# A change to a kernel

A Trainium2 kernel in raw Bass. Each change is traced through the code before it is run; then its result is given, and at the end why.

## The inputs

The reference program's inputs, by name, type and shape:

~~~text
L0_attn_query: float32 [1, 2048, 128]
L0_attn_gain: float32 []
L0_attn_w_q: float32 [128, 128]
L0_attn_w_k: float32 [128, 128]
L0_attn_w_v: float32 [128, 128]
L0_attn_w_o: float32 [128, 128]
L0_ffn_W_r: float32 [128, 128]
L0_ffn_W_k: float32 [128, 128]
L0_ffn_W_v: float32 [128, 128]
L0_ffn_mu_r: float32 [128]
L0_ffn_mu_k: float32 [128]
L1_attn_W1: float32 [128, 128]
L1_attn_b1: float32 [128]
L1_attn_W2: float32 [128, 16]
L1_attn_b2: float32 [16]
L1_attn_W3: float32 [128, 16]
L1_attn_b3: float32 [16]
L1_attn_Wl1: float32 [128, 128]
L1_attn_bl1: float32 [128]
L1_attn_Wl2: float32 [128, 128]
L1_attn_bl2: float32 [128]
L1_attn_Wf1: float32 [256, 128]
L1_attn_bf1: float32 [128]
L1_attn_Wf2: float32 [128, 128]
L1_attn_bf2: float32 [128]
L1_attn_state_init: float32 [1, 128, 16]
L1_attn_A: float32 [128, 16]
L1_ffn_w1_w: float32 [512, 128]
L1_ffn_w1_s: float32 [512]
L1_ffn_w2_w: float32 [512, 128]
L1_ffn_w2_s: float32 [512]
L1_ffn_h1_w: float32 [512, 512]
L1_ffn_h1_s: float32 [512]
L1_ffn_h2_w: float32 [512, 512]
L1_ffn_h2_s: float32 [512]
L1_ffn_w3_w: float32 [128, 512]
L1_ffn_w3_s: float32 [128]
~~~

## The kernel

This version passes the check below. Parts that the changes do not touch are left out, as marked.

~~~python
from contextlib import ExitStack
import numpy as np
import concourse.bass as bass
from concourse import mybir
F32 = mybir.dt.float32
F32R = mybir.dt.float32r
ALU = mybir.AluOpType
ACT = mybir.ActivationFunctionType
AX = mybir.AxisListType
P = 128
CH = 512
HEADS = 16
HD = P // HEADS
NS = 16
GN = 2
NG = NS // GN
# ... lines 17 to 19 left out
MU_R, MU_K, BL1, BL2, BF1, BF2, B1, S3, S1, S2, SH1, SH2, B23 = 0, 1, 2, 3, 4, 5, 6, 7, 8, 12, 16, 20, 24
A_COL = 25
GAIN_COL = A_COL + NS
NSMALL = GAIN_COL + 1
def build(nc, t, out):
    x_d = t["x"]
    out_d = out.rearrange("a (n p) c -> (a p) n c", p=P)
    T = x_d.shape[1]
    NCH = T // CH
    NT = T // P
    TPC = CH // P
    HID = t["w_mlp"].shape[2]
    KH = HID // P
# ... lines 33 to 35 left out
    with ctx:
        def sb(name, shape, dt=F32):
            return ctx.enter_context(nc.sbuf_tensor(name, shape, dt))
        def sem(name):
            return ctx.enter_context(nc.semaphore(name))
        ps = ctx.enter_context(nc.psum_tensor("ps", [P, 8, CH], F32))
        ident = sb("ident", [P, P])
        ones = sb("ones", [P, P])
        centre = sb("centre", [P, P])
        centre_r = sb("centre_r", [P, P], F32R)
        ones_n = sb("ones_n", [32, P])
        res_centre = sb("res_centre", [P, P])
        mask = sb("mask", [P, P])
        vec = sb("vec", [P, NSMALL])
# ... lines 50 to 68 left out
        w1 = sb("w1", [P, 7, 2, P], F32R)
        h0T = sb("h0T", [96, P])
        h0hi = sb("h0hi", [96, P], F32R)
        eps_ln = sb("eps_ln", [P, 1])
        h0sel = sb("h0sel", [96, NS, P], F32R)
        amin = sb("amin", [P, NS])
        amax = sb("amax", [P, NS])
        nfill = 3 + 2 * KH
        NFILL = (nfill + 3) // 4
        LOW_SPANS = ((0, 4), (4, 6), (6, 8), (8, 10), (10, 11))
        NLOW = len(LOW_SPANS)
        wf = sb("wf", [P, nfill, 2, HID], F32R)
        ss = sb("ss", [P, NCH * 2, 2, 2, HEADS])
        qkrec = sb("qkrec", [P, NCH * 2, 2, HEADS])
        stats = sb("stats", [P, 2, TPC, 6])
# ... lines 84 to 93 stand in the diff
        sq = bdl[:, :].rearrange("p (n c) -> p n c", c=CH)
        w1raw = bdl[:, T // 2:T // 2 + 7 * P].rearrange("p (w c) -> p w c", c=P)
        FILL = T // HID
        staged = [b[:, :].rearrange("p (f c) -> p f c", c=HID) for b in (bs1, bs3, bx2)]
# ... lines 98 to 107 stand in the diff
        ld_x = [sem(f"ld_x{c}") for c in range(NCH)]
        ld_f = [sem(f"ld_f{j}") for j in range(NFILL)]
        ld_wa, ld_vec, ld_w0, ld_w1, ld_h0, stored = [
            sem(n) for n in ("ld_wa", "ld_vec", "ld_w0", "ld_w1", "ld_h0", "stored")]
        pads, ident_ok, mask_ok, consts = [sem(n) for n in ("pads", "ident_ok", "mask_ok", "consts")]
        wnorm_ok, wo_step, ws_ok, wT_mm, wqk_hi, wqk_lo, woT_ok = [
            sem(n) for n in ("wnorm_ok", "wo_step", "ws_ok", "wT_mm", "wqk_hi",
                             "wqk_lo", "woT_ok")]
        mu1_ok, w0f_ok, w0_hi, w0_lo, w1_hi, w1_lo = [
            sem(n) for n in ("mu1_ok", "w0f_ok", "w0_hi", "w0_lo", "w1_hi", "w1_lo")]
        h0f_ok, h0sel_ok, a_ok = [
            sem(n) for n in ("h0f_ok", "h0sel_ok", "a_ok")]
        fill_hi0, fill_hi, fill_lo = [sem(n) for n in ("fill_hi0", "fill_hi", "fill_lo")]
        x_hi, x_lo, qk_mm, sq_ok, k_ok, ss_ok, nrm_ok, nrm_step, qn_ok = [
            sem(n) for n in ("x_hi", "x_lo", "qk_mm", "sq_ok", "k_ok", "ss_ok", "nrm_ok", "nrm_step", "qn_ok")]
        sc_mm, sm_ok, smax_ok, exp_ok, srec_ok, prob_ok, u_mm, u_ok, m_mm, mix_ok = [
            sem(n) for n in ("sc_mm", "sm_ok", "smax_ok", "exp_ok", "srec_ok", "prob_ok", "u_mm", "u_ok", "m_mm",
                             "mix_ok")]
        y1_mm, y1_sq, y1_var, y1_ln, y1_rs, x1_ok, x1_hi = [
            sem(n) for n in ("y1_mm", "y1_sq", "y1_var", "y1_ln", "y1_rs", "x1_ok", "x1_hi")]
        rk_mm, th_ok, relu_ok, k2_ok, k2_hi, v_mm, p_ok, y2_ok, y2_mm, y2_sq, y2_var, y2_ln, y2_rs = [
            sem(n) for n in ("rk_mm", "th_ok", "relu_ok", "k2_ok", "k2_hi", "v_mm", "p_ok", "y2_ok", "y2_mm", "y2_sq",
# ... lines 130 to 145 stand in the diff
        mlp_mm, m_act, m_full, m_hi, m_lo_p, m_lo_v = [
            sem(n) for n in ("mlp_mm", "mlp_act", "mlp_full", "mlp_hi", "mlp_lo_pool", "mlp_lo_dve")]
        o_mm, o_y, o_T, o_st, o_stat, o_mv, o_sd, o_rs, o_ok = [
            sem(n) for n in ("o_mm", "o_y", "o_T", "o_st", "o_stat", "o_mv", "o_sd", "o_rs", "o_ok")]
        def cs(c):
            return slice(c * CH, (c + 1) * CH)
        def full(b):
            return b.bitcast(F32)
        def mm3(dst, w, xs, start=True, stop=True):
            nc.tensor.matmul(dst, w[0], xs[0], start=start, stop=False)
            nc.tensor.matmul(dst, w[0], xs[1], start=False, stop=False)
            return nc.tensor.matmul(dst, w[1], xs[0], start=False, stop=stop)
        def pair(w, *i):
            return w[(slice(None), *i, 0)], w[(slice(None), *i, 1)]
        def parts(b, c, shift=0):
            s = slice(c * CH + shift, (c + 1) * CH + shift)
            return b[:, 0, s], b[:, 1, s]
# ... lines 163 to 169 stand in the diff
            i = e // NG
            return slice(2 * i * CH, 2 * (i + 1) * CH)
        NE = NG * NCH // 2
        NORM_GROUPS = ((0, NCH), (NCH, NCH + 2), (NCH + 2, 2 * NCH))
# ... lines 174 to 180 stand in the diff
            if stage == 0:
                return (PAIR + 2 * KH) * i + 2 * (k * KH + o)
            return (PAIR + 2 * KH) * i + 4 * KH + (2 * (stage - 1) + k) * KH + o
        def low_on_dve(n):
            return n % PAIR >= 2 * KH and n % 2 == 1
        def wait_low(eng, n):
            on_dve = sum(low_on_dve(j) for j in range(n + 1))
# ... lines 188 to 190 left out
        def wait_bank(pe, b):
            if b >= RING:
                i, r = divmod(b - RING, PAIR + 2 * KH)
                if r >= 4 * KH:
                    pe.wait_ge(m_act, PAIR * i + r - 2 * KH + 1)
                elif r % 2:
                    pe.wait_ge(m_full, 2 * KH * i + r // 2 + 1)
# ... lines 198 to 201 left out
        def _(sp):
            sp.dma_start(wa[:, :, :], t["w_attn"]).then_inc(ld_wa, 16)
            sp.dma_start(vec[:, :], t["small"]).then_inc(ld_vec, 16)
            for c in range(NCH):
                sp.dma_start(bx2[:, cs(c)], x_d[:, cs(c)]).then_inc(ld_x[c], 16)
# ... lines 207 to 221 left out
        def _(pool):
# ... lines 223 to 234 left out
            def fill_low(f):
                src = staged[f // FILL][:, f % FILL, :]
                g.tensor_tensor(wf[:, f, 1, :], src, full(wf[:, f, 0, :]), ALU.subtract).then_inc(fill_lo, 1)
# ... lines 238 to 255 left out
            for f in range(*fill_span(1)):
                fill_low(f)
            pool.wait_ge(fill_hi, 2)
            for f in range(*fill_span(2)):
                fill_low(f)
            pool.wait_ge(mask_ok, 2)
            pool.wait_ge(h0f_ok, 3)
# ... lines 263 to 279 stand in the diff
                if r:
                    pool.wait_ge(e_vp, r)
                g.tensor_scalar(zmax, bdl[:, pair_tokens(e)], amax[:, n:n + 1], 0.0, ALU.mult,
# ... lines 283 to 289 stand in the diff
                    pool.wait_ge(e_t, GN * e + j + 1)
                    g.tensor_tensor(vbuf[e % NB][:, j, :], vbuf[e % NB][:, j, :], zmax, ALU.add).then_inc(e_vp, 1)
# ... lines 292 to 300 stand in the diff
                        for o in range(KH):
                            n = mtile(i, stage, k, o)
                            if low_on_dve(n):
                                continue
                            pool.wait_ge(m_hi, n + 1)
                            sl = slot[(2 * stage + k) % 3]
                            g.tensor_tensor(sl[:, 1, o, :], hbuf[k][:, o, :], full(sl[:, 0, o, :]),
                                            ALU.subtract).then_inc(m_lo_p, 1)
        @block.scalar
        def _(act):
# ... lines 311 to 313 left out
            for i in range(4):
                a.activation(bxt[:, i * P:(i + 1) * P], wa[:, i, :], ACT.Square, accum_out=wss[:, i:i + 1]).then_inc(wnorm_ok, 1)
# ... lines 316 to 321 left out
            def head_sd(h):
                g0, g1 = NORM_GROUPS[h]
                act.wait_ge(ss_ok, g1)
                a.activation(ss[:, g0:g1], ss[:, g0:g1], ACT.Sqrt, scale=1.0 / HD).then_inc(nrm_ok, 1)
            for p in range(2 * NCH):
# ... lines 327 to 329 left out
                a.activation(sq[:, p % 2, :], ps[:, p, :], ACT.Square).then_inc(sq_ok, 1)
# ... lines 331 to 355 left out
            def rstds(var_sem, ln_sem, rs_sem, buf, bank, chunks=range(NCH)):
                for c in chunks:
                    act.wait_ge(var_sem, c + 1)
                    a.activation(buf[:, cs(c)], ps[:, bank + c, :], ACT.Ln, bias=eps_ln[:, :]).then_inc(ln_sem, 1)
                    act.wait_ge(ln_sem, c + 1)
                    a.activation(buf[:, cs(c)], buf[:, cs(c)], ACT.Exp, scale=-0.5).then_inc(rs_sem, 1)
            def square_and_norm(mm_sem, sq_sem, var_sem, ln_sem, rs_sem):
                def square(c):
                    act.wait_ge(mm_sem, c + 1)
                    a.activation(bs1[:, cs(c)], ps[:, 4 + c, :], ACT.Square).then_inc(sq_sem, 1)
                square(0)
                for c in range(NCH):
                    if c + 1 < NCH:
                        square(c + 1)
                    rstds(var_sem, ln_sem, rs_sem, bs2, 0, [c])
            act.wait_ge(fill_lo, FILL)
            square_and_norm(y1_mm, y1_sq, y1_var, y1_ln, y1_rs)
            for c in range(NCH):
                act.wait_ge(rk_mm, c + 1)
                act.wait_ge(y1_var, c + 1)
                a.activation(bs1[:, cs(c)], ps[:, c, :], ACT.Tanh, scale=0.5).then_inc(th_ok, 1)
                a.activation(bs2[:, cs(c)], ps[:, 4 + c, :], ACT.Relu).then_inc(relu_ok, 1)
# ... lines 378 to 380 left out
                a.activation(bs3[:, cs(c)], bs2[:, cs(c)], ACT.Square).then_inc(k2_ok, 1)
# ... lines 382 to 384 left out
            for c in range(NCH):
                act.wait_ge(l1_mm, c + 1)
                a.activation(bs1[:, cs(c)], ps[:, 4 + c, :], ACT.Relu, bias=vec[:, BL1:BL1 + 1]).then_inc(l1_ok, 1)
            for c in range(NCH):
                act.wait_ge(l2_mm, c + 1)
                a.activation(bs3[:, cs(c)], ps[:, c, :], ACT.Tanh, bias=vec[:, BL2:BL2 + 1]).then_inc(l2_ok, 1)
            act.preload_act_table_set(LN_EXP)
            for c in range(NCH):
                act.wait_ge(f1_mm, c + 1)
                a.activation(bs1[:, cs(c)], ps[:, 4 + c, :], ACT.Relu, bias=vec[:, BF1:BF1 + 1]).then_inc(f1_ok, 1)
# ... lines 395 to 425 stand in the diff
                    a.activation(vbuf[e % NB][:, j, :], bdl[:, pair_tokens(e)], ACT.Exp,
                                 scale=amin[:, n:n + 1]).then_inc(e_t, 1)
            def state_da(e):
                on_pool = sum(v_on_pool(h, j) for h in range(e + 1) for j in range(GN))
                act.wait_ge(e_v, (e + 1) * GN - on_pool)
# ... lines 431 to 452 stand in the diff
            for i in range(NCH // 2):
                for stage, s in ((0, S1), (1, SH1), (2, SH2)):
                    for k in range(2):
                        for o in range(KH):
                            n = mtile(i, stage, k, o)
# ... lines 458 to 464 stand in the diff
                        norm_sd(i - 1, 0)
                        norm_sd(i - 1, 1)
            act.preload_act_table(ACT.Sqrt)
            norm_sd(NCH // 2 - 1, 0)
            norm_sd(NCH // 2 - 1, 1)
        @block.vector
        def _(dve):
            v = nc.vector
            v.memset(ones[:, :], 1.0 / P).then_inc(o_ok, 1)
            dve.wait_ge(o_ok, 1)
            v.memset(ones_n[:, :], 1.0).then_inc(consts, 1)
            v.memset(full(x1r[:, :, 0:2]), 0.0).then_inc(consts, 1)
            v.memset(eps_ln[:, :], EPS_LN).then_inc(consts, 1)
            dve.wait_ge(ident_ok, 1)
            v.tensor_scalar(centre[:, :], ident[:, :], 1.0 / P, None, ALU.subtract).then_inc(consts, 1)
            dve.wait_ge(consts, 4)
            v.tensor_copy(centre_r[:, :], centre[:, :]).then_inc(consts, 1)
            v.tensor_scalar(res_centre[:, :], centre[:, :], float(res_gain), None, ALU.mult).then_inc(consts, 1)
            def x_high(c):
                dve.wait_ge(ld_x[c], 16)
                v.tensor_copy(xr[:, 0, cs(c)], bx2[:, cs(c)]).then_inc(x_hi, 1)
            def x_low(c):
                dve.wait_ge(x_hi, c + 1)
                v.tensor_tensor(xr[:, 1, cs(c)], bx2[:, cs(c)], full(xr[:, 0, cs(c)]), ALU.subtract).then_inc(x_lo, 1)
            dve.wait_ge(wnorm_ok, 5)
            v.tensor_scalar(wnorm[:, :], wnorm[:, :], float(np.sqrt(P) * EPS_MP), None, ALU.add).then_inc(wnorm_ok, 1)
# ... lines 491 to 494 left out
            v.tensor_scalar(wnorm[:, :], wnorm[:, :], gain, None, ALU.mult).then_inc(wnorm_ok, 1)
            dve.wait_ge(wnorm_ok, 8)
            for i in range(4):
                v.tensor_scalar(wa[:, i, :], wa[:, i, :], wnorm[:, i:i + 1], None, ALU.mult).then_inc(ws_ok, 1)
# ... lines 499 to 582 left out
            def split(full_sem, hi_sem, lo_sem, full_buf, dst, c):
                hi, lo = dst(c)
                dve.wait_ge(full_sem, c + 1)
                v.tensor_copy(hi, full_buf[:, cs(c)]).then_inc(hi_sem, 1)
                dve.wait_ge(hi_sem, c + 1)
                v.tensor_tensor(lo, full_buf[:, cs(c)], full(hi), ALU.subtract).then_inc(lo_sem, 1)
            for c in range(NCH):
                dve.wait_ge(y1_rs, c + 1)
                v.tensor_tensor(bx1[:, cs(c)], ps[:, 4 + c, :], bs2[:, cs(c)], ALU.mult).then_inc(x1_ok, 1)
                split(x1_ok, x1_hi, x1_lo, bx1, lambda c: parts(x1r, c, 2), c)
            def gate(c):
                dve.wait_ge(v_mm, c + 1)
                dve.wait_ge(th_ok, c + 1)
                v.scalar_tensor_tensor(bs1[:, cs(c)], bs1[:, cs(c)], 1.0, ps[:, c, :], ALU.add,
                                       ALU.mult).then_inc(p_ok, 1)
                dve.wait_ge(p_ok, c + 1)
                wait_split(dve, k2_lo, c)
                v.scalar_tensor_tensor(bs3[:, cs(c)], bs1[:, cs(c)], 0.5, bx1[:, cs(c)], ALU.mult,
                                       ALU.add).then_inc(y2_ok, 1)
# ... lines 602 to 608 left out
            lows_max(NLOW - 1)
            gate(NCH - 1)
            dve.wait_ge(fill_lo, nfill)
            for c in range(NCH):
                dve.wait_ge(y2_rs, c + 1)
                v.tensor_tensor(bx2[:, cs(c)], ps[:, 4 + c, :], bs2[:, cs(c)], ALU.mult).then_inc(x2_ok, 1)
                split(x2_ok, x2_hi, x2_lo, bx2, lambda c: parts(xr, c), c)
            for c in range(NCH):
                split(l1_ok, l1_hi, l1_lo, bs1, lambda c: parts(tr, c), c)
            for c in range(NCH):
                split(l2_ok, l2_hi, l2_lo, bs3, lambda c: parts(lr, c), c)
            for c in range(NCH):
                split(f1_ok, f1_hi, f1_lo, bs1, lambda c: parts(tr, c), c)
# ... lines 622 to 685 stand in the diff
                    gate_tile(0)
                for o in range(KH):
                    n = mtile(i, stage, k, o)
                    sl = slot[(2 * stage + k) % 3]
                    if stage == 0:
                        if o + 1 < KH:
                            gate_tile(o + 1)
                        dve.wait_ge(m_full, 2 * KH * i + k * KH + o + 1)
                    else:
                        dve.wait_ge(m_act, n + 1)
                    v.tensor_copy(sl[:, 0, o, :], hbuf[k][:, o, :]).then_inc(m_hi, 1)
                    if low_on_dve(n):
                        dve.wait_ge(m_hi, n + 1)
                        v.tensor_tensor(sl[:, 1, o, :], hbuf[k][:, o, :], full(sl[:, 0, o, :]),
# ... lines 700 to 710 stand in the diff
                me, mo, m2e, m2o = [stats[:, k, :, j] for j in (1, 4, 2, 5)]
                v.tensor_tensor(mv[:, k, :, 0], me, mo, ALU.add).then_inc(o_stat, 1)
                v.tensor_tensor(mdif[:, k, :], me, mo, ALU.subtract).then_inc(o_stat, 1)
                v.tensor_tensor(mv[:, k, :, 1], m2e, m2o, ALU.add).then_inc(o_stat, 1)
                dve.wait_ge(o_stat, (2 * i + k) * 5 + 2)
                v.tensor_tensor(mdif[:, k, :], mdif[:, k, :], mdif[:, k, :], ALU.mult).then_inc(o_stat, 1)
                dve.wait_ge(o_stat, (2 * i + k) * 5 + 1)
                v.tensor_scalar(mv[:, k, :, 0], mv[:, k, :, 0], 0.5, None, ALU.mult).then_inc(o_stat, 1)
                dve.wait_ge(o_stat, (2 * i + k) * 5 + 4)
                v.scalar_tensor_tensor(mv[:, k, :, 1], mdif[:, k, :], P / 4.0, mv[:, k, :, 1], ALU.mult,
                                       ALU.add).then_inc(o_mv, 1)
            def normalise(i, k):
                dve.wait_ge(o_sd, 2 * i + k + 1)
# ... lines 724 to 730 stand in the diff
                                    ALU.mult).then_inc(o_ok, 1)
            for i in range(NCH // 2):
                for stage in range(3):
                    for k in range(2):
                        mlp_tiles(i, stage, k)
                        if i > 0 and stage == 0:
                            residual(i - 1, k)
                    if i > 0 and stage == 0:
# ... lines 739 to 742 left out
            last = NCH // 2 - 1
            residual(last, 0)
            residual(last, 1)
# ... lines 746 to 750 left out
        def _(pe):
# ... lines 752 to 754 left out
            for i in range(3):
                last = m.transpose(ps[:, 7, i * P:(i + 1) * P], wa[:, i, :], ident[:, :])
            last.then_inc(wT_mm, 1)
            pe.wait_ge(wqk_lo, 1)
            for p in range(2 * NCH):
# ... lines 760 to 762 left out
                for h in range(2):
                    tok = slice((2 * p + h) * P, (2 * p + h + 1) * P)
                    last = mm3(ps[:, p, h * 2 * P:(h + 1) * 2 * P], (xr[:, 0, tok], xr[:, 1, tok]),
                               (wqk[:, 0, :], wqk[:, 1, :]))
                last.then_inc(qk_mm, 1)
            for n in range(NT):
# ... lines 769 to 771 left out
                last = m.matmul(ps[:, 0, 0:P], q_sb[:, n, :], k_sb[:, n, :], start=(n == 0), stop=(n == NT - 1))
# ... lines 773 to 794 left out
            def rk(c):
                wait_split(pe, x1_lo, c)
                for bank, w in ((c, 0), (4 + c, 2)):
                    mm3(ps[:, bank, :], pair(w0, w), parts(x1r, c, 2), stop=False)
                    last = mm3(ps[:, bank, :], pair(w0, w + 1), parts(x1r, c, 1), start=False)
# ... lines 800 to 825 left out
            for c in range(NCH):
                wait_split(pe, x2_lo, c)
                mm3(ps[:, 4 + c, :], pair(w1, 0), parts(xr, c)).then_inc(l1_mm, 1)
            for c in range(NCH):
                wait_split(pe, l1_lo, c)
                mm3(ps[:, c, :], pair(w1, 1), parts(tr, c)).then_inc(l2_mm, 1)
            for c in range(NCH):
                mm3(ps[:, 4 + c, :], pair(w1, 2), parts(xr, c), stop=False)
                wait_split(pe, l2_lo, c)
                mm3(ps[:, 4 + c, :], pair(w1, 3), parts(lr, c), start=False).then_inc(f1_mm, 1)
            for c in range(NCH):
                wait_split(pe, f1_lo, c)
# ... lines 838 to 856 stand in the diff
                        last = m.matmul(ps[:, 2 * j + k, :], h0sel[:, n, :], tr[0:96, 0, cs(2 * (e // NG) + k)],
# ... lines 858 to 867 stand in the diff
                if e == NE - 1:
                    pe.wait_ge(e_add_last, 1)
# ... lines 870 to 917 stand in the diff
                for o in tiles:
                    b = mbank(i, stage, k, o)
                    wait_bank(pe, b)
# ... lines 921 to 927 stand in the diff
            def output(low_weights, i, k):
# ... lines 929 to 949 stand in the diff
                        hidden(low_weights, i, 1, 0, range(2))
                        token_major(i - 1, 0)
                        token_major(i - 1, 1)
                        hidden(low_weights, i, 1, 0, range(2, KH))
                    else:
                        hidden(low_weights, i, 1, 0, range(KH))
                    hidden(low_weights, i, 1, 1, range(KH))
                    for k in range(2):
                        hidden(low_weights, i, 2, k, range(KH))
                for k in range(2):
                    output(low_weights, NCH // 2 - 1, k)
                for k in range(2):
                    token_major(NCH // 2 - 1, k)
            pe.wait_ge(low_flag, 1)
            has_low = pe.value_load(low_any[0:1, 0:1].bitcast(mybir.dt.int32))
# ... lines 965 to 1026 left out
~~~

## The check

Each version is built for the chip and then run in the instruction-level simulator with its race detector on. The run must end, and the outputs must be finite and agree with the reference within bounds. A version can fail by a data race, a semaphore race, a deadlock, NaN or inf, wrong values, a read of memory that it has not written, or a refusal by the build. The simulator fills memory that was never written with NaN and refuses most reads of bytes that still belong to an earlier tile. The race detector takes semaphore waits and drains, with what follows from them, as order. Queue order serves between TensorE's matmuls and transposes, except in the row-tile case below; on another engine it does not order a compute instruction's write after an earlier compute instruction's read, whatever the distance. It also counts as data races, when nothing orders them, two engines on one PSUM bank and 32-partition quadrant, reads included; two matmuls from different row tiles of one tiling mode into one bank and quadrant; and two Pool instructions in which different Q7 cores both read or both write the same 16 partitions, the cores being counted from each operand's start partition. A wait on an engine's compute instruction covers its earlier compute instructions. Most reads of SBUF or PSUM bytes last written under another tensor's name are refused, padding included.

## Change 1, to the kernel above

~~~diff
--- before.py
+++ after.py
@@ -84,10 +84,14 @@
         mdif = sb("mdif", [P, 2, TPC])
         mv = sb("mv", [P, 2, TPC, 2])
         rstd = sb("rstd", [P, 2, TPC])
+        def sb_and_f32(name, width):
+            at = -(-nc.sbuf_base // 32) * 32
+            rounded = sb(name, [P, 2, width], F32R)
+            return rounded, nc.alloc_sbuf_tensor_at(name + "_f32", [P, 2, width], F32, offset=at)
+        tr, t_f32 = sb_and_f32("tr", T)
+        lr, l_f32 = sb_and_f32("lr", T)
+        x1r, x1_f32 = sb_and_f32("x1r", T + 2)
         xr = sb("xr", [P, 2, T], F32R)
-        x1r = sb("x1r", [P, 2, T + 2], F32R)
-        tr = sb("tr", [P, 2, T], F32R)
-        lr = sb("lr", [P, 2, T], F32R)
         bx1, bs1, bs2, bs3, bx2, bxt, bdl = [sb(n, [P, T]) for n in ("bx1", "bs1", "bs2", "bs3", "bx2", "bxt", "bdl")]
         q_sb = bx1[:, :].rearrange("p (n c) -> p n c", c=P)
         k_sb = bxt[:, :].rearrange("p (n c) -> p n c", c=P)
@@ -98,10 +102,14 @@
         slot = [xr[:, :, :].rearrange("p s (k n) -> p s k n", k=KH),
                 x1r[:, :, 2:].rearrange("p s (k n) -> p s k n", k=KH),
                 tr[:, :, :].rearrange("p s (k n) -> p s k n", k=KH)]
-        vbuf = [b[:, :].rearrange("p (k n) -> p k n", k=GN) for b in (bx1, bx2, bs1, bs2, bs3)]
+        vbuf = [b.rearrange("p (k n) -> p k n", k=GN)
+                for b in (bx1[:, :], bx2[:, :], x1_f32[:, 0, 2:], x1_f32[:, 1, 2:], bs1[:, :],
+                          bs2[:, :], bs3[:, :])]
         NB = len(vbuf)
-        y3sq = [b[:, c * CH:(c + 1) * CH] for b in (bxt, bdl) for c in (2, 3)]
-        zmax = bxt[:, 0:2 * CH]
+        zmax = t_f32[:, 1, 0:2 * CH]
+        products = l_f32[0:32, 0, :]
+        D_BANK = (6, 7, 4, 5)
+        delta_ps = ps[:, 6:8, :]
         hbuf = [b[:, :].rearrange("p (k n) -> p k n", k=KH) for b in (bs1, bs2)]
         low_max = sb("low_max", [P, NLOW])
         low_any = sb("low_any", [P, 1])
@@ -130,16 +138,16 @@
                              "y2_var", "y2_ln", "y2_rs")]
         x2_ok, x2_hi, l1_mm, l1_ok, l1_hi, l2_mm, l2_ok, l2_hi = [
             sem(n) for n in ("x2_ok", "x2_hi", "l1_mm", "l1_ok", "l1_hi", "l2_mm", "l2_ok", "l2_hi")]
-        f1_mm, f1_ok, f1_hi, xt_mm, xt_ok, xt_hi, d_mm, d_abs, d_exp, d_ln, d_max, d_ok = [
+        f1_mm, f1_ok, f1_hi, xt_mm, xt_ok, xt_hi, d_mm, d_abs, d_exp, d_ln, d_max, d_ok0, d_ok1, d_ps = [
             sem(n) for n in ("f1_mm", "f1_ok", "f1_hi", "xt_mm", "xt_ok", "xt_hi", "d_mm", "d_abs", "d_exp", "d_ln",
-                             "d_max", "d_ok")]
-        c_mm, c_hi, c_lo, b_ok, bc_ok, bc_mm, g_ok, o2_ok = [
-            sem(n) for n in ("c_mm", "c_hi", "c_lo", "b_ok", "bc_ok", "bc_mm", "g_ok", "o2_ok")]
-        e_first, e_t, e_v, e_zp, e_vp, e_da, e_ch, e_p, e_add, e_add_last, e_sum = [
-            sem(n) for n in ("e_first", "e_t", "e_v_dve", "e_z_pool", "e_v_pool", "e_da", "e_ch", "e_p", "e_add",
+                             "d_max", "d_ok_dve", "d_ok_pool", "d_ps")]
+        c_mm, c_full, c_hi, c_lo, b_ok, bc_ok, bc_mm, g_ok, o2_ok = [
+            sem(n) for n in ("c_mm", "c_full", "c_hi", "c_lo", "b_ok", "bc_ok", "bc_mm", "g_ok", "o2_ok")]
+        e_t, e_v, e_zp, e_vp, e_da, e_ch, e_p, e_add, e_add_last, e_sum = [
+            sem(n) for n in ("e_t", "e_v_dve", "e_z_pool", "e_v_pool", "e_da", "e_ch", "e_p", "e_add",
                              "e_add_last", "e_sum")]
-        y3_sq, y3_var, y3_ln, y3_rs, x3_ok, x3_hi = [
-            sem(n) for n in ("y3_sq", "y3_var", "y3_ln", "y3_rs", "x3_ok", "x3_hi")]
+        y3_sq, y3_cp, y3_var, y3_ln, y3_rs, x3_ok, x3_hi = [
+            sem(n) for n in ("y3_sq", "y3_copy", "y3_var", "y3_ln", "y3_rs", "x3_ok", "x3_hi")]
         low_ok, low_mm, low_flag = [sem(n) for n in ("low_ok", "low_mm", "low_flag")]
         x1_lo, k2_lo, x2_lo, l1_lo, l2_lo, f1_lo, xt_lo, x3_lo = [
             sem(n) for n in ("x1_lo", "k2_lo", "x2_lo", "l1_lo", "l2_lo", "f1_lo", "xt_lo", "x3_lo")]
@@ -163,7 +171,7 @@
         def wait_split(eng, lo_sem, c):
             eng.wait_ge(lo_sem, c + 1)
         def v_on_pool(e, j):
-            return e % 2 == 1 and e > 1 and j == 1
+            return e % 4 != 0 and 2 < e < NE - 1 and j == 1
         def group_states(e):
             return [(e % NG) * GN + j for j in range(GN)]
         def pair_tokens(e):
@@ -174,7 +182,11 @@
         def fill_span(j):
             return j * FILL, min((j + 1) * FILL, nfill)
         PAIR = 6 * KH
-        RING = 6
+        RING_BANKS = (0, 1, 2, 3, 6, 7)
+        RING = len(RING_BANKS)
+        OUT_BANK = 4
+        def ring(b):
+            return ps[:, RING_BANKS[b % RING], :]
         def mtile(i, stage, k, o):
             return PAIR * i + (2 * stage + k) * KH + o
         def mbank(i, stage, k, o):
@@ -263,17 +275,31 @@
             for j in range(3):
                 state_rows(j)
             pool.wait_ge(h0sel_ok, 3)
-            for pair_ in range(NCH // 2):
-                for c in (2 * pair_, 2 * pair_ + 1):
-                    pool.wait_ge(d_ln, c + 1)
-                    pool.wait_ge(d_max, c + 1)
-                    g.tensor_tensor(bdl[:, cs(c)], bs1[:, cs(c)], bs2[:, cs(c)], ALU.add).then_inc(d_ok, 1)
-                for c in (2 * pair_, 2 * pair_ + 1):
-                    pool.wait_ge(d_ok, c + 1)
-                    wait_split(pool, xt_lo, c)
-                    g.tensor_tensor(bxt[:, cs(c)], bxt[:, cs(c)], bdl[:, cs(c)], ALU.mult).then_inc(g_ok, 1)
+            def c_parts(c):
+                pool.wait_ge(c_full, c + 1)
+                g.tensor_copy(tr[0:96, 0, cs(c)], bs3[0:96, cs(c)]).then_inc(c_hi, 1)
+                pool.wait_ge(c_hi, c + 1)
+                g.tensor_tensor(tr[32:64, 0, cs(c)], bs3[32:64, cs(c)], full(tr[32:64, 0, cs(c)]),
+                                ALU.subtract).then_inc(c_lo, 1)
+                pool.wait_ge(c_lo, c + 1)
+            def gain_of(c):
+                wait_split(pool, xt_lo, c)
+                g.tensor_tensor(bxt[:, cs(c)], bxt[:, cs(c)], bdl[:, cs(c)], ALU.mult).then_inc(g_ok, 1)
+            c_parts(0)
+            c_parts(1)
+            pool.wait_ge(d_ok0, 2)
+            gain_of(0)
+            gain_of(1)
+            c_parts(2)
+            c_parts(3)
+            for c in (2, 3):
+                pool.wait_ge(d_ln, c + 1)
+                pool.wait_ge(d_max, c + 1)
+                g.tensor_tensor(bdl[:, cs(c)], bs1[:, cs(c)], bs2[:, cs(c)], ALU.add).then_inc(d_ok1, 1)
+                pool.wait_ge(d_ok1, c - 1)
+                gain_of(c)
             pool.wait_ge(a_ok, 2)
-            pool.wait_ge(e_first, 2)
+            pool.wait_ge(xt_mm, NCH)
             on_pool = [(e, j, n) for e in range(NE) for j, n in enumerate(group_states(e)) if v_on_pool(e, j)]
             def z_product(r):
                 e, j, n = on_pool[r]
@@ -283,7 +309,7 @@
                                 ALU.add).then_inc(e_zp, 1)
             z_product(0)
             r = 0
-            for e in range(1, NE, 2):
+            for e in range(1, NE):
                 if r < len(on_pool) and on_pool[r][0] == e:
                     _, j, n = on_pool[r]
                     pool.wait_ge(e_zp, r + 1)
@@ -292,9 +318,10 @@
                     r += 1
                     if r < len(on_pool):
                         z_product(r)
-                pool.wait_ge(e_p, e)
-                b = vbuf[(e - 1) % NB]
-                g.tensor_tensor(b[:, 0, :], b[:, 0, :], b[:, 1, :], ALU.add).then_inc(e_add, 1)
+                if e % 2:
+                    pool.wait_ge(e_p, e)
+                    b = vbuf[(e - 1) % NB]
+                    g.tensor_tensor(b[:, 0, :], b[:, 0, :], b[:, 1, :], ALU.add).then_inc(e_add, 1)
             for i in range(NCH // 2):
                 for stage in range(3):
                     for k in range(2):
@@ -395,31 +422,26 @@
             for c in range(NCH):
                 act.wait_ge(xt_mm, c + 1)
                 a.activation(bxt[:, cs(c)], ps[:, c, :], ACT.Identity, bias=vec[:, BF2:BF2 + 1]).then_inc(xt_ok, 1)
-            def softplus(c):
+            def magnitude(c):
                 act.wait_ge(d_mm, c + 1)
-                a.activation(bs1[:, cs(c)], ps[:, 4 + c, :], ACT.Abs, bias=vec[:, B1:B1 + 1]).then_inc(d_abs, 1)
+                a.activation(bs1[:, cs(c)], ps[:, D_BANK[c], :], ACT.Abs, bias=vec[:, B1:B1 + 1]).then_inc(d_abs, 1)
+            def log_part(c):
                 act.wait_ge(d_abs, c + 1)
                 a.activation(bs1[:, cs(c)], bs1[:, cs(c)], ACT.Exp, scale=-1.0).then_inc(d_exp, 1)
                 act.wait_ge(d_exp, c + 1)
                 a.activation(bs1[:, cs(c)], bs1[:, cs(c)], ACT.Ln, bias=1.0).then_inc(d_ln, 1)
-            def c_high(c):
+            def c_and_b(c):
                 act.wait_ge(c_mm, c + 1)
-                a.activation(tr[0:96, 0, cs(c)], ps[0:96, c, :], ACT.Identity, bias=vec[0:96, B23:B23 + 1]).then_inc(c_hi, 1)
-            softplus(0)
-            softplus(1)
-            c_high(0)
-            c_high(1)
-            softplus(2)
-            c_high(2)
-            softplus(3)
-            c_high(3)
+                a.activation(bs3[:, cs(c)], ps[:, c, :], ACT.Identity, bias=vec[:, B23:B23 + 1]).then_inc(c_full, 1)
             def state_t(e):
                 if e == 0:
-                    act.wait_ge(d_ok, 2)
-                if e == 2:
-                    act.wait_ge(d_ok, NCH)
+                    act.wait_ge(d_ok0, 2)
                 if e == 4:
-                    act.wait_ge(bc_mm, NCH)
+                    act.wait_ge(d_ps, 2)
+                    act.wait_ge(d_ok1, 2)
+                if e == 6:
+                    act.wait_ge(c_lo, NCH)
+                    act.wait_ge(bc_ok, NCH)
                 if e >= NB:
                     act.wait_ge(e_sum, 2 * (e - NB + 1))
                 for j, n in enumerate(group_states(e)):
@@ -431,22 +453,41 @@
                 if on_pool:
                     act.wait_ge(e_vp, on_pool)
                 a.activation(vbuf[e % NB][:, :, :], vbuf[e % NB][:, :, :], ACT.Exp, scale=-1.0, bias=1.0).then_inc(e_da, 1)
+            def y3_square(c):
+                act.wait_ge(e_sum, 2 * NG * (c // 2 + 1) - 1 + c % 2)
+                a.activation(bdl[:, cs(c)], ps[:, 4 + c % 2, :], ACT.Square).then_inc(y3_sq, 1)
+            def y3_rstd(c):
+                act.wait_ge(y3_var, c + 1)
+                a.activation(bdl[:, cs(c)], ps[:, 4 + c % 2, :], ACT.Ln, bias=eps_ln[:, :]).then_inc(y3_ln, 1)
+                act.wait_ge(y3_ln, c + 1)
+                a.activation(bdl[:, cs(c)], bdl[:, cs(c)], ACT.Exp, scale=-0.5).then_inc(y3_rs, 1)
+            for c in (0, 1):
+                magnitude(c)
+                log_part(c)
+            c_and_b(0)
+            c_and_b(1)
+            magnitude(2)
+            magnitude(3)
             act.wait_ge(a_ok, 2)
             state_t(0)
+            c_and_b(2)
+            c_and_b(3)
             for e in range(NE):
                 if e + 1 < NE:
                     state_t(e + 1)
                 state_da(e)
+                if e < 2:
+                    log_part(2 + e)
                 if e == NG + 2:
-                    act.wait_ge(e_first, NCH)
-                    act.wait_ge(e_sum, 2 * NG)
-                    for c in range(2):
-                        a.activation(y3sq[c], ps[:, 4 + c, :], ACT.Square).then_inc(y3_sq, 1)
-            rstds(y3_var, y3_ln, y3_rs, bx2, 0, range(2))
-            for c in range(2, NCH):
-                act.wait_ge(e_sum, 2 * NE - NCH + c + 1)
-                a.activation(y3sq[c], ps[:, 4 + c, :], ACT.Square).then_inc(y3_sq, 1)
-            rstds(y3_var, y3_ln, y3_rs, bx2, 0, range(2, NCH))
+                    y3_square(0)
+                    y3_square(1)
+                if e == NG + 3:
+                    y3_rstd(0)
+                    y3_rstd(1)
+            y3_square(2)
+            y3_square(3)
+            y3_rstd(2)
+            y3_rstd(3)
             def norm_sd(i, k):
                 act.wait_ge(o_mv, 2 * i + k + 1)
                 a.activation(rstd[:, k, :], mv[:, k, :, 1], ACT.Sqrt, scale=1.0 / P, bias=eps_ln[:, :]).then_inc(o_sd, 1)
@@ -458,7 +499,7 @@
                             act.wait_ge(mlp_mm, n + 1)
                             if n >= 2 * KH:
                                 wait_low(act, n - 2 * KH)
-                            a.activation(hbuf[k][:, o, :], ps[:, mbank(i, stage, k, o) % RING, :],
+                            a.activation(hbuf[k][:, o, :], ring(mbank(i, stage, k, o)),
                                          ACT.Gelu if stage else ACT.Silu,
                                          scale=vec[:, s + o:s + o + 1]).then_inc(m_act, 1)
                     if i > 0 and stage == 0:
@@ -622,64 +663,87 @@
             for c in range(NCH):
                 split(xt_ok, xt_hi, xt_lo, bxt, lambda c: parts(x1r, c, 2), c)
             dve.wait_ge(low_mm, 1)
-            v.tensor_reduce(low_any[:, :], ps[:, 7, 0:NLOW], AX.X, ALU.add).then_inc(low_flag, 1)
+            v.tensor_reduce(low_any[:, :], ps[:, 5, 0:NLOW], AX.X, ALU.add).then_inc(low_flag, 1)
             def positive(c):
                 dve.wait_ge(d_abs, c + 1)
-                v.tensor_scalar(bs2[:, cs(c)], ps[:, 4 + c, :], vec[:, B1:B1 + 1], 0.0, ALU.add,
+                v.tensor_scalar(bs2[:, cs(c)], ps[:, D_BANK[c], :], vec[:, B1:B1 + 1], 0.0, ALU.add,
                                 ALU.max).then_inc(d_max, 1)
-            def c_low_and_products(c):
-                dve.wait_ge(c_hi, c + 1)
-                v.tensor_scalar(bs3[0:32, cs(c)], ps[96:128, c, :], vec[96:128, B23:B23 + 1], None,
-                                ALU.add).then_inc(b_ok, 1)
-                v.scalar_tensor_tensor(tr[32:64, 0, cs(c)], ps[32:64, c, :], vec[32:64, B23:B23 + 1],
-                                       full(tr[32:64, 0, cs(c)]), ALU.add, ALU.subtract).then_inc(c_lo, 1)
+            def c_times_b(c):
+                dve.wait_ge(c_full, c + 1)
+                v.tensor_copy(products[:, cs(c)], bs3[96:128, cs(c)]).then_inc(b_ok, 1)
                 dve.wait_ge(b_ok, c + 1)
-                v.scalar_tensor_tensor(bs3[0:32, cs(c)], ps[0:32, c, :], vec[0:32, B23:B23 + 1], bs3[0:32, cs(c)],
-                                       ALU.add, ALU.mult).then_inc(bc_ok, 1)
-            positive(0)
-            positive(1)
-            c_low_and_products(0)
-            c_low_and_products(1)
+                v.tensor_tensor(products[:, cs(c)], bs3[0:32, cs(c)], products[:, cs(c)], ALU.mult).then_inc(bc_ok, 1)
             def direct(c):
                 dve.wait_ge(g_ok, c + 1)
                 dve.wait_ge(bc_mm, c + 1)
-                v.tensor_tensor(bxt[:, cs(c)], bxt[:, cs(c)], ps[:, 4 + c, :], ALU.mult).then_inc(o2_ok, 1)
+                v.tensor_tensor(bxt[:, cs(c)], bxt[:, cs(c)], ps[:, 4 + c % 2, :], ALU.mult).then_inc(o2_ok, 1)
             def state_v(e):
                 for j, n in enumerate(group_states(e)):
                     if not v_on_pool(e, j):
                         dve.wait_ge(e_t, GN * e + j + 1)
-                        v.scalar_tensor_tensor(vbuf[e % NB][:, j, :], bdl[:, pair_tokens(e)], amax[:, n:n + 1],
-                                               vbuf[e % NB][:, j, :], ALU.mult, ALU.add).then_inc(e_v, 1)
+                        tile = vbuf[e % NB][:, j, :].rearrange("p (k n) -> p k n", n=CH)
+                        v.scalar_tensor_tensor(tile, delta_ps, amax[:, n:n + 1], tile, ALU.mult,
+                                               ALU.add).then_inc(e_v, 1)
+            def delta_of_second_pair():
+                dve.wait_ge(d_ok1, 2)
+                dve.wait_ge(e_v, sum(not v_on_pool(e, j) for e in range(NG) for j in range(GN)))
+                v.tensor_copy(delta_ps, bdl[:, pair_tokens(NG)].rearrange("p (k n) -> p k n", n=CH)).then_inc(d_ps, 1)
+                dve.wait_ge(d_ps, 3)
             def state_p(e):
                 dve.wait_ge(e_da, e + 1)
                 dve.wait_ge(e_ch, e + 1)
                 v.tensor_tensor(vbuf[e % NB].rearrange("p j (k n) -> p (j k) n", n=CH),
                                 vbuf[e % NB].rearrange("p j (k n) -> p (j k) n", n=CH), ps[:, 0:4, :],
                                 ALU.mult).then_inc(e_p, 1)
+            def y3_copy(c):
+                dve.wait_ge(y3_sq, c + 1)
+                v.tensor_copy(bxt[:, cs(c)], ps[:, 4 + c % 2, :]).then_inc(y3_cp, 1)
+            def x3(c):
+                dve.wait_ge(y3_rs, c + 1)
+                v.tensor_tensor(bxt[:, cs(c)], bxt[:, cs(c)], bdl[:, cs(c)], ALU.mult).then_inc(x3_ok, 1)
+                split(x3_ok, x3_hi, x3_lo, bxt, lambda c: parts(lr, c), c)
+            positive(0)
+            positive(1)
+            for c in (0, 1):
+                dve.wait_ge(d_ln, c + 1)
+                dve.wait_ge(d_max, c + 1)
+                v.tensor_tensor(bdl[:, cs(c)], bs1[:, cs(c)], bs2[:, cs(c)], ALU.add).then_inc(d_ok0, 1)
+            for c in (0, 1):
+                v.tensor_tensor(ps[:, 6 + c, :], bs1[:, cs(c)], bs2[:, cs(c)], ALU.add).then_inc(d_ps, 1)
             positive(2)
-            c_low_and_products(2)
+            positive(3)
+            c_times_b(0)
+            c_times_b(1)
+            dve.wait_ge(a_ok, 2)
+            dve.wait_ge(d_ps, 2)
             state_v(0)
-            positive(3)
-            c_low_and_products(3)
-            direct(0)
-            direct(1)
+            c_times_b(2)
+            c_times_b(3)
             for e in range(NE):
+                if e + 1 == NG:
+                    delta_of_second_pair()
                 if e + 1 < NE:
                     state_v(e + 1)
                 state_p(e)
                 if e in (0, 1):
-                    direct(2 + e)
+                    direct(2 * e)
+                    direct(2 * e + 1)
+                if e == NG + 2:
+                    y3_copy(0)
+                    y3_copy(1)
+                if e in (NG + 4, NG + 5):
+                    x3(e - NG - 4)
             b = vbuf[(NE - 1) % NB]
             dve.wait_ge(e_p, NE)
             v.tensor_tensor(b[:, 0, :], b[:, 0, :], b[:, 1, :], ALU.add).then_inc(e_add_last, 1)
-            for c in range(NCH):
-                dve.wait_ge(y3_rs, c + 1)
-                v.tensor_tensor(bx2[:, cs(c)], ps[:, 4 + c, :], bx2[:, cs(c)], ALU.mult).then_inc(x3_ok, 1)
-                split(x3_ok, x3_hi, x3_lo, bx2, lambda c: parts(lr, c), c)
+            y3_copy(2)
+            y3_copy(3)
+            x3(2)
+            x3(3)
             def mlp_tiles(i, stage, k):
                 def gate_tile(o):
                     dve.wait_ge(m_act, mtile(i, stage, k, o) + 1)
-                    v.scalar_tensor_tensor(hbuf[k][:, o, :], ps[:, (mbank(i, stage, k, o) + 1) % RING, :],
+                    v.scalar_tensor_tensor(hbuf[k][:, o, :], ring(mbank(i, stage, k, o) + 1),
                                            vec[:, S2 + o:S2 + o + 1], hbuf[k][:, o, :], ALU.mult,
                                            ALU.mult).then_inc(m_full, 1)
                 if stage == 0:
@@ -700,11 +764,11 @@
                                         ALU.subtract).then_inc(m_lo_v, 1)
             def residual(i, k):
                 dve.wait_ge(o_mm, 2 * i + k + 1)
-                v.scalar_tensor_tensor(bs3[:, k * CH:(k + 1) * CH], ps[:, RING + k, :], vec[:, S3:S3 + 1],
-                                       bx2[:, cs(2 * i + k)], ALU.mult, ALU.add).then_inc(o_y, 1)
+                v.scalar_tensor_tensor(bs3[:, k * CH:(k + 1) * CH], ps[:, OUT_BANK + k, :], vec[:, S3:S3 + 1],
+                                       bxt[:, cs(2 * i + k)], ALU.mult, ALU.add).then_inc(o_y, 1)
             def norm_stats(i, k):
                 dve.wait_ge(o_T, 2 * i + k + 1)
-                yt = ps[:, RING + k, :].rearrange("p (n c) -> p n c", c=P)
+                yt = ps[:, OUT_BANK + k, :].rearrange("p (n c) -> p n c", c=P)
                 for n in range(TPC):
                     v.bn_stats(stats[:, k, n, :], yt[:, n, :]).then_inc(o_st, 1)
                 dve.wait_ge(o_st, (2 * i + k + 1) * TPC)
@@ -724,7 +788,7 @@
                 v.reciprocal(rstd[:, k, :], rstd[:, k, :]).then_inc(o_rs, 1)
                 dve.wait_ge(o_rs, 2 * i + k + 1)
                 dve.wait_ge(o_stat, (2 * i + k) * 5 + 5)
-                yt = ps[:, RING + k, :].rearrange("p (n c) -> p n c", c=P)
+                yt = ps[:, OUT_BANK + k, :].rearrange("p (n c) -> p n c", c=P)
                 for n in range(TPC):
                     v.tensor_scalar(bdl[:, bass.ds((2 * i + k) * CH + n * P, P)], yt[:, n, :],
                                     mv[:, k, n, 0:1], rstd[:, k, n:n + 1], ALU.subtract,
@@ -838,19 +902,21 @@
                 mm3(ps[:, c, :], pair(w1, 4), parts(tr, c)).then_inc(xt_mm, 1)
             pe.wait_ge(low_ok, NLOW)
             pe.wait_ge(f1_ok, NCH)
-            m.matmul(ps[:, 7, 0:NLOW], ones[:, :], low_max[:, :], start=True, stop=True).then_inc(low_mm, 1)
+            m.matmul(ps[:, 5, 0:NLOW], ones[:, :], low_max[:, :], start=True, stop=True).then_inc(low_mm, 1)
             for c in range(NCH):
                 wait_split(pe, xt_lo, c)
                 if c == 3:
                     pe.wait_ge(low_flag, 1)
-                mm3(ps[:, 4 + c, :], pair(w1, 5), parts(x1r, c, 2)).then_inc(d_mm, 1)
-            for c in range(NCH):
+                mm3(ps[:, D_BANK[c], :], pair(w1, 5), parts(x1r, c, 2)).then_inc(d_mm, 1)
                 mm3(ps[:, c, :], pair(w1, 6), parts(x1r, c, 2)).then_inc(c_mm, 1)
-            for c in range(NCH):
+            def b_times_c(c):
                 pe.wait_ge(bc_ok, c + 1)
-                pe.wait_ge(d_abs, c + 1)
-                pe.wait_ge(d_max, c + 1)
-                m.matmul(ps[:, 4 + c, :], ones_n[:, :], bs3[0:32, cs(c)], start=True, stop=True).then_inc(bc_mm, 1)
+                if c < 2:
+                    pe.wait_ge(d_abs, c + 3)
+                    pe.wait_ge(d_max, c + 3)
+                else:
+                    pe.wait_ge(o2_ok, c - 1)
+                m.matmul(ps[:, 4 + c % 2, :], ones_n[:, :], products[:, cs(c)], start=True, stop=True).then_inc(bc_mm, 1)
             def state_ch(e):
                 for j, n in enumerate(group_states(e)):
                     for k in range(2):
@@ -858,10 +924,13 @@
                                         start=True, stop=True)
                 last.then_inc(e_ch, 1)
             def state_first(c):
-                pe.wait_ge(o2_ok, c + 1)
+                if c < 2:
+                    pe.wait_ge(o2_ok, c + 3)
+                else:
+                    pe.wait_ge(y3_ln, c - 1)
                 for h in range(2):
-                    m.matmul(ps[:, 4 + c, :], centre_r[:, :], xr[:, h, cs(c)], start=(h == 0), stop=False)
-                m.matmul(ps[:, 4 + c, :], centre[:, :], bxt[:, cs(c)], start=False, stop=False).then_inc(e_first, 1)
+                    m.matmul(ps[:, 4 + c % 2, :], centre_r[:, :], xr[:, h, cs(c)], start=(h == 0), stop=False)
+                m.matmul(ps[:, 4 + c % 2, :], centre[:, :], bxt[:, cs(c)], start=False, stop=False)
             def state_sum(e):
                 if e % 2 == 0:
                     pe.wait_ge(e_add, e // 2 + 1)
@@ -870,48 +939,61 @@
                 added = e % 2 == 0 or e == NE - 1
                 for k in range(2):
                     for j in range(1 if added else GN):
-                        last = m.matmul(ps[:, 4 + 2 * (e // NG) + k, :], centre[:, :],
+                        last = m.matmul(ps[:, 4 + k, :], centre[:, :],
                                         vbuf[e % NB][:, j, k * CH:(k + 1) * CH], start=False,
                                         stop=(e % NG == NG - 1 and (added or j == GN - 1)))
                     last.then_inc(e_sum, 1)
+            def y3_variance(c):
+                pe.wait_ge(y3_sq, c + 1)
+                pe.wait_ge(y3_cp, c + 1)
+                m.matmul(ps[:, 4 + c % 2, :], ones[:, :], bdl[:, cs(c)], start=True, stop=True).then_inc(y3_var, 1)
             pe.wait_ge(h0sel_ok, 3)
-            pe.wait_ge(c_lo, NCH)
-            pe.wait_ge(bc_ok, NCH)
+            pe.wait_ge(c_lo, 2)
+            pe.wait_ge(c_full, NCH)
             state_ch(0)
-            state_first(0)
-            state_first(1)
+            b_times_c(0)
+            b_times_c(1)
             for e in range(NE - 1):
                 pe.wait_ge(e_p, e + 1)
+                if e == NG - 1:
+                    pe.wait_ge(c_lo, NCH)
                 state_ch(e + 1)
-                if e:
+                if e == 0:
+                    b_times_c(2)
+                    b_times_c(3)
+                if e == 1:
+                    state_first(0)
+                    state_first(1)
+                if 1 <= e <= NG or e > NG + 4:
                     state_sum(e - 1)
-                if e in (5, 7):
-                    state_first((e - 1) // 2)
+                if e == NG + 2:
+                    y3_variance(0)
+                    y3_variance(1)
+                if e == NG + 3:
+                    state_first(2)
+                    state_first(3)
+                    state_sum(NG)
+                    state_sum(NG + 1)
+                if e == NG + 4:
+                    state_sum(NG + 2)
+                    state_sum(NG + 3)
             pe.wait_ge(e_p, NE)
-            for c in range(NCH):
-                if c == 2:
-                    state_sum(NE - 2)
-                    state_sum(NE - 1)
-                pe.wait_ge(y3_sq, c + 1)
-                m.matmul(ps[:, c, :], ones[:, :], y3sq[c], start=True, stop=True).then_inc(y3_var, 1)
+            state_sum(NE - 2)
+            state_sum(NE - 1)
             def product(low_weights, dst, f, wo, x, start=True, stop=True):
                 m.matmul(dst, wf[:, f, 0, wo], x[0], start=start, stop=False)
                 last = m.matmul(dst, wf[:, f, 0, wo], x[1], start=False, stop=stop and not low_weights)
                 if low_weights:
                     last = m.matmul(dst, wf[:, f, 1, wo], x[0], start=False, stop=stop)
                 return last
-            def gated(low_weights, i, k):
+            def gated(low_weights, i, k, tiles):
                 wait_split(pe, x3_lo, 2 * i + k)
-                for o in range(KH):
+                for o in tiles:
                     wo = slice(o * P, (o + 1) * P)
                     for f in range(2):
                         b = mbank(i, 0, k, o) + f
                         wait_bank(pe, b)
-                        if b < 4:
-                            pe.wait_ge(y3_ln, b + 1)
-                        elif b < RING:
-                            pe.wait_ge(x3_ok, b - 3)
-                        last = product(low_weights, ps[:, b % RING, :], f, wo, parts(lr, 2 * i + k))
+                        last = product(low_weights, ring(b), f, wo, parts(lr, 2 * i + k))
                     last.then_inc(mlp_mm, 1)
             def hidden(low_weights, i, stage, k, tiles):
                 src = slot[(2 * stage - 2 + k) % 3]
@@ -921,7 +1003,7 @@
                     for kk in range(KH):
                         if o == 0:
                             wait_low(pe, mtile(i, stage - 1, k, kk))
-                        last = product(low_weights, ps[:, b % RING, :], 3 + (stage - 1) * KH + kk,
+                        last = product(low_weights, ring(b), 3 + (stage - 1) * KH + kk,
                                        slice(o * P, (o + 1) * P), (src[:, 0, kk, :], src[:, 1, kk, :]),
                                        start=(kk == 0), stop=(kk == KH - 1))
                     last.then_inc(mlp_mm, 1)
@@ -929,21 +1011,29 @@
                 src = slot[(4 + k) % 3]
                 if i > 0:
                     pe.wait_ge(o_ok, (2 * i - 1 + k) * TPC + 1)
+                else:
+                    pe.wait_ge(y3_ln, NCH)
                 for kk in range(KH):
                     wait_low(pe, mtile(i, 2, k, kk))
-                    last = product(low_weights, ps[:, RING + k, :], 2, slice(kk * P, (kk + 1) * P),
+                    last = product(low_weights, ps[:, OUT_BANK + k, :], 2, slice(kk * P, (kk + 1) * P),
                                    (src[:, 0, kk, :], src[:, 1, kk, :]), start=(kk == 0), stop=(kk == KH - 1))
                 last.then_inc(o_mm, 1)
             def token_major(i, k):
                 pe.wait_ge(o_y, 2 * i + k + 1)
                 for n in range(TPC):
-                    last = m.transpose(ps[:, RING + k, n * P:(n + 1) * P],
+                    last = m.transpose(ps[:, OUT_BANK + k, n * P:(n + 1) * P],
                                        bs3[:, k * CH + n * P:k * CH + (n + 1) * P], ident[:, :])
                 last.then_inc(o_T, 1)
             def mlp(low_weights):
                 for i in range(NCH // 2):
                     for k in range(2):
-                        gated(low_weights, i, k)
+                        if i == 0 and k == 0:
+                            gated(low_weights, i, k, range(RING // 2))
+                            y3_variance(2)
+                            y3_variance(3)
+                            gated(low_weights, i, k, range(RING // 2, KH))
+                        else:
+                            gated(low_weights, i, k, range(KH))
                         if i > 0:
                             output(low_weights, i - 1, k)
                     if i > 0:
~~~

### Trace

1. Hunks in order.
- 84: `tr`, `lr`, `x1r` each gain an F32 alias tensor at the same offset, named `tr_f32`, `lr_f32`, `x1r_f32`.
- 98: `vbuf` grows to NB=7 with two `x1_f32` rows; `zmax` moves to `t_f32[:,1,0:1024]`; `products` is `l_f32[0:32,0]`; `D_BANK=(6,7,4,5)`; `delta_ps` is banks 6-7.
- 130: new semaphores `d_ok0`, `d_ok1`, `d_ps`, `c_full`, `y3_cp`; `e_first` removed.
- 163: `v_on_pool` widened.
- 174: ring banks (0,1,2,3,6,7), `OUT_BANK=4`.
- 263, 283, 292 (Pool): `c_parts`, `gain_of`, the add for chunks 2-3, per-e loop.
- 395, 431, 458 (ACT): `magnitude`, `log_part`, `c_and_b` into `bs3`, y3 work in `bdl`.
- 622, 700, 724 (DVE): `c_times_b`, delta written to banks 6-7, `y3_copy`, `x3` in `bxt`.
- 838 to 929 (PE): interleaved d and c matmuls, banks 4-5 reused, `y3_variance`, ring.

2. Constants: eight banks and `ps[:, 4 + c]` give NCH=4, T=2048. NG=8, NE=16, NB=7. `v_on_pool` holds for j=1 and e in 3,5,6,7,9,10,11,13,14.

3. Are alias bytes read under the name that last wrote them?
- `vbuf[2]`, `vbuf[3]` (`x1_f32`): `state_t` writes each under the alias before `state_v`, `state_da`, `state_p`, `state_sum` read it.
- `zmax`: `z_product` writes, then the add reads after `e_zp >= r+1`.
- `products`: `tensor_copy` writes, `b_ok` gates the multiply, `bc_ok` gates PE.
- Back under the old names: `x3` writes both halves of `lr` in `split` before `gated` reads them (`x3_lo`). `slot[1]` and `slot[2]` get high and low parts written before PE reads.
- `state_ch` reads `tr[0:96, 0]`, written as `tr` by `c_parts`.
No read crosses names.

4. Are the alias writes ordered after the old readers? `products` overwrites `lr`, read by the f1 matmuls: DVE waits `c_full`, which follows `c_mm`, a later PE instruction. `zmax` overwrites `tr[:,1]`, read by the xt matmuls: `pool.wait_ge(xt_mm, NCH)`. `vbuf[2]` overwrites `x1r`, read by the c matmuls: ACT has waited `c_mm >= 4` in `c_and_b(3)` before `state_t(2)`. `c_parts(c)` overwrites `tr[.,0]` after `c_full`, hence after `xt_mm`. These four close.

5. The c matmul lost its own loop. `mm3(ps[:, c])` overwrites bank c, read by ACT's xt evacuation. It now follows `wait_split(pe, xt_lo, c)`, and `xt_lo` follows `xt_ok >= c+1`. The bank is free by then.

6. Banks 4-7, d phase. Banks 6, 7, 4 were last read by ACT's f1 Relu: `pe.wait_ge(f1_ok, NCH)`. Bank 5 holds the low sum; c=3 writes `D_BANK[3]=5` after `low_flag >= 1`. ACT `magnitude(c)` and DVE `positive(c)` share a bank, ordered by `d_abs >= c+1`. The DVE writes to banks 6-7 follow `d_ln` (after ACT's read) and `d_max` (its own read). The output is fp32 from two SBUF inputs, legal. `state_v` takes one PSUM tensor input, legal.

7. `c_and_b(c)` writes all 128 partitions of `bs3[:, cs(c)]`. Earlier readers are DVE's l2 splits, covered through `c_mm`, `xt_lo`. Pool `c_parts` reads `bs3[32:64]` and `tr[32:64]`, all operands starting at partition 32; copy to subtract is ordered by `c_hi`, and the block ends on `c_lo`. DVE `c_times_b` reads the same `bs3` in SBUF, read against read. Its `tensor_tensor` inputs both start at partition 0. Pool wrote an fp32r destination before, in `fill_low`, and the operands here are SBUF only.

8. Pool against Pool. `gain_of(0)` and `gain_of(1)` touch disjoint columns, all operands from partition 0, so the same core serves each 16 partitions. `c_parts` counts cores from each operand's start: the subtract on partitions 32-63 uses cores 0-1 where the copy used cores 2-3, with `c_hi` between them. Then `gain_of(1)` has no wait on its completion before `c_parts(2)`. `gain_of(1)` reads partitions 32-47 with core 2. The copy in `c_parts(2)` starts at 0, so cores match. The subtract waits `c_hi`, which covers earlier Pool instructions, and `c_lo` closes it afterwards. The explicit waits answer that rule.

9. Reuse of `vbuf` by `state_t`.
- e=0 writes `bx1`, last read by DVE's `gate`; `d_ok0 >= 2` covers it. e=1 writes `bx2`, likewise.
- e=4 writes `bs1`: read by DVE's adds (`d_ps >= 2`) and Pool's adds (`d_ok1 >= 2`). ACT's `log_part(2)`, `log_part(3)` come at e=0,1; `state_t(4)` at e=3; `d_ok1` follows `d_ln`.
- e=5 writes `bs2`: same waits.
- e=6 writes `bs3`: `c_lo >= 4`, `bc_ok >= 4`.
- e>=7: `e_sum >= 2*(e-6)`.

10. Deadlock through deferred `state_sum`? PE order: sums 0..7 at e=1..8; none at e=9,10; sums 8,9 at e=11; 10,11 at e=12; 12 at 13; 13 at 14; 14,15 after. ACT iteration e issues `state_t(e+1)`, needing sum e-6. `state_t(15)` at e=14 needs sum 8, issued at PE e=11, which needs `y3_ln >= 1,2` from ACT e=11, which needs `y3_var` from PE e=10, which needs `y3_sq` (ACT e=10) and `y3_cp` (DVE e=10), and `e_p >= 11`. All earlier. `y3_square(c)` waits 15,16,31,32: the sum-7 and sum-15 increments. Pool reaches its `d_ok1` adds after `c_full >= 4` and `d_ln >= 4` (ACT e=1); ACT e=0,1 need `e_v` only, no Pool work until e=3. DVE `direct(2)`, `direct(3)` at e=1 need `g_ok >= 4`, thus `d_ln >= 4`, which follows `state_da(1)`, needing `state_v(1)`, issued at DVE e=0. No cycle appears.

11. Banks 4-5 chain. `b_times_c(0,1)` wait `d_abs`, `d_max >= 3,4`; `(2,3)` wait `o2_ok >= 1,2`; `state_first(0,1)` wait `o2_ok >= 3,4` and precede sum 0. Square, copy (`y3_sq`), variance (`y3_cp`), Ln (`y3_var`), `state_first(2,3)` (`y3_ln`), `output` (`y3_ln >= 4`). Is `b_times_c`, K=32, a row-tile clash? Both use row tile 0.

12. `bdl` overwritten by `y3_square`. Chunks 0-1 were read by ACT `state_t(<8)`, Pool `z_product` and `gain_of`. `state_da(10)` waited `e_vp`, covering Pool, and DVE consumed `e_t`, seen through `e_v`. Chunks 2-3 after `e_sum >= 31`, via `e_p`, `e_da`; DVE's copy of `bdl` precedes `e_p`. `y3_rstd` writes after PE's read via `y3_var`.

13. `bxt` overwritten by `y3_copy`: `state_first` read it; `y3_sq` follows `e_sum`, a later matmul. `x3(c)` reads `bxt` written by `y3_copy(c)` on DVE with no direct wait, but `y3_rs` follows `y3_var`, which follows `y3_cp`. `direct(c)` precedes through `o2_ok`. `x3` overwrites `lr` over `products`, read by PE long before `y3_var`.

14. `delta_of_second_pair` at e=7 waits for all e<8 `e_v` counts, `d_ok1`, then `d_ps >= 3`. The ring reuses banks 6-7 and 0-3 after `pe.wait_ge(e_p, NE)`, which covers `state_v(15)`. `d_ps`, `e_add`, `d_ok0`, `d_ok1` each have one incrementing engine. Early `gated` makes ACT write `hbuf[0]` (`bs1`, `vbuf[4]`, e=11), read by sum 11, before `mlp_mm`.

15. `sb_and_f32` relies on `nc.sbuf_base` and the aligned offset; the allocator is not printed, and the aliases add no bytes by intent.

16. Weighing. No printed line leaves a race, a cycle or a cross-name read. The riskiest new access is `state_t(4)` writing `bs1` over the DVE and Pool reads, closed by `d_ps >= 2` and `d_ok1 >= 2`. Residual risk lies in the alias placement and the Pool core rule. The forecast is a pass.

Verdict before the run: it passes the check (chance of passing: 66 in 100).

### Result

The version passed the check. It also gave the right result on a Trainium2 chip.

## Why change 1 passed

A near version failed with a data race:

~~~text
RaceCondition: Serialization hazard (Pool instruction with Q7 core 0 reading SBUF partitions 32-47 then Pool instruction with Q7 core 2 reading SBUF partitions 32-47): the earlier instruction is Pool instruction #30 and engine Pool is only synchronized with Pool instructions through #29 when the current instruction issues; two Q7 cores both reading, or both writing, the same 16 SBUF partitions at the same time can corrupt data and hang the Pool engine (seen on trn2 hardware). Make the Pool engine wait for the earlier instruction's completion before it issues the current one.
Earlier instruction:
[cut]
~~~

From that version to this one:

~~~diff
--- before.py
+++ after.py
@@ -282,4 +282,5 @@
                 g.tensor_tensor(tr[32:64, 0, cs(c)], bs3[32:64, cs(c)], full(tr[32:64, 0, cs(c)]),
                                 ALU.subtract).then_inc(c_lo, 1)
+                pool.wait_ge(c_lo, c + 1)
             def gain_of(c):
                 wait_split(pool, xt_lo, c)
~~~

The most fragile place is the new Pool block `c_parts`. Its subtract has all operands on partitions 32-63: `g.tensor_tensor(tr[32:64, 0, cs(c)], bs3[32:64, cs(c)], full(tr[32:64, 0, cs(c)]), ALU.subtract)`. Cores are counted from an operand's start partition, so core 0 serves partitions 32-47 there. The next Pool instruction starts at partition 0: the copy of `bs3[0:96]` in the following `c_parts`, the multiply in `gain_of(0)` after `c_parts(1)`, or the add into `bdl` after `c_parts(3)`. In each one, core 2 serves 32-47.

The deciding rule comes from the message and the check: two Pool instructions in which different cores both read, or both write, the same 16 partitions need a completion wait between them. The columns may differ. The Trainium skill's "GPSIMD Engine Reference" also says consecutive Pool instructions are no barrier between cores.

`pool.wait_ge(c_lo, c + 1)` after the subtract supplies that wait, and `pool.wait_ge(c_hi, c + 1)` covers the opposite direction before it.

The near version lacks the `c_lo` wait. Its message names core 0 and then core 2 reading 32-47, with Pool synchronized only through #29 while #30 is outstanding. In Pool's program order the first pair left without a wait is the subtract of `c_parts(0)` and the copy of `c_parts(1)`; the copy's only wait, `c_full >= 2`, comes from ACT and does not cover the subtract. With the wait, the version passed the check and gave the right result on a chip.

The trace in hindsight. Step 8 decided it: cores counted from the start partition, `c_hi` before the subtract, `c_lo` after it.

Step 9 is false in "`bx1`, last read by DVE's `gate`; ... e=1 writes `bx2`, likewise": `bx2` is read by the x2 `split`, not `gate`; `d_ok0 >= 2` still covers it, being a later DVE increment.



Step 15 rested on the unprinted allocator; step 9's "last read" on left-out lines. The pass settles the alias placement and the Pool core doubt of step 16.

To carry over. When a change adds a Pool instruction whose operands start at a nonzero partition beside Pool instructions starting at 0, recount the cores per 16 partitions from each start and check for a completion wait both before and after it, even where the columns differ.
